# A change to a kernel

A Trainium2 kernel in raw Bass. Each change is traced through the code before it is run; then its result is given, and at the end why.

## The inputs

From the reference program:

~~~python
kernel_name = 'mk_lm_tower_d4_tok_ids256_r4_b9722d'
~~~

The reference program's inputs, by name, type and shape:

~~~text
x: int32 [4, 512]
mask_BSS_b0_1: bool [4, 512, 512]
fside_BSS_rel_dist: float32 [4, 512, 512]
L0_tok_atom_embed: float32 [100, 64]
L0_tok_neighbor_embed: float32 [100, 64]
L0_tok_w_rd: float32 [64]
L0_tok_w1: float32 [128, 64]
L0_tok_b1: float32 [64]
L0_tok_gamma: float32 [64]
L0_tok_beta: float32 [64]
L0_tok_w2: float32 [64, 64]
L0_tok_b2: float32 [64]
L0_attn_Wks: float32 [8, 64, 32]
L0_attn_Wqs: float32 [8, 64, 32]
L0_attn_Wvs: float32 [8, 64, 64]
L0_attn_Wo: float32 [8, 64, 64]
L0_ffn_gate_w: float32 [64, 16]
L0_ffn_gate_b: float32 [16]
L0_ffn_w1: float32 [16, 64, 128]
L0_ffn_b1: float32 [16, 128]
L0_ffn_w2: float32 [16, 128, 64]
L0_ffn_b2: float32 [16, 64]
L0_ffn_gamma: float32 [64]
L0_ffn_beta: float32 [64]
L1_attn_Wq: float32 [64, 64]
L1_attn_Wk: float32 [64, 64]
L1_attn_Wv: float32 [64, 64]
L1_ffn_W_gat: float32 [64, 16]
L1_ffn_att_src: float32 [4, 4]
L1_ffn_att_dst: float32 [4, 4]
L1_ffn_b_gat: float32 [16]
L1_ffn_ln_gamma: float32 [16]
L1_ffn_ln_beta: float32 [16]
L1_ffn_W1: float32 [4, 64, 128]
L1_ffn_b1: float32 [4, 128]
L1_ffn_W2: float32 [4, 128, 64]
L1_ffn_b2: float32 [4, 64]
L1_ffn_edge_index: int32 [2, 262144]
L2_attn_W_qkv: float32 [192, 64]
L2_attn_b_qkv: float32 [192]
L2_attn_kln_w: float32 [16, 1, 4]
L2_attn_kln_b: float32 [16, 1, 4]
L2_attn_vln_w: float32 [16, 1, 4]
L2_attn_vln_b: float32 [16, 1, 4]
L2_attn_W_proj: float32 [64, 64]
L2_attn_b_proj: float32 [64]
L2_ffn_router_w: float32 [8, 64]
L2_ffn_w1: float32 [8, 64, 64]
L2_ffn_b1: float32 [8, 64]
L2_ffn_w2: float32 [8, 64, 64]
L2_ffn_b2: float32 [8, 64]
L3_attn_Q: float32 [8, 32, 64]
L3_attn_K: float32 [8, 32, 64]
L3_attn_VO: float32 [8, 64, 64]
L3_ffn_ln1_w: float32 [64]
L3_ffn_ln2_w: float32 [64]
L3_ffn_wq: float32 [64, 64]
L3_ffn_wk: float32 [32, 64]
L3_ffn_wv: float32 [32, 64]
L3_ffn_wo: float32 [64, 64]
L3_ffn_router_w: float32 [8, 64]
L3_ffn_w1: float32 [8, 170, 64]
L3_ffn_w2: float32 [8, 64, 170]
L3_ffn_w3: float32 [8, 170, 64]
~~~

## The kernel

This version passes the check below. Parts that the changes do not touch are left out, as marked.

~~~python
from contextlib import ExitStack, contextmanager, nullcontext
import numpy as np
import concourse.bass as bass
from concourse import mybir
F32 = mybir.dt.float32
BF16 = mybir.dt.bfloat16
I32 = mybir.dt.int32
F8 = mybir.dt.float8e5
U8 = mybir.dt.uint8
U32 = mybir.dt.uint32
ALU = mybir.AluOpType
ACT = mybir.ActivationFunctionType
AX = mybir.AxisListType
P = 128
B, S, D = 4, 512, 64
NT = B * S // P
TB = S // P
N = B * S
# ... lines 19 to 25 left out
        self.sem = ctx.enter_context(nc.semaphore(name))
# ... lines 27 to 33 left out
    def at(self, k):
        return self.i * self.per + (self.start + k) if self.per else self.start + k
def bc(ap, axis, n):
    shape = list(ap.shape)
    shape.insert(axis, n)
    return ap.unsqueeze(axis).to_broadcast(shape)
# ... lines 40 to 42 left out
    at = {}
    a = 0
    for n, w in CONSTS.items():
        at[n] = out[:, a:a + w]
# ... lines 47 to 77 left out
def _program(nc, T, out, ctx):
# ... lines 79 to 86 left out
    PS = ctx.enter_context(nc.psum_tensor("PS", [P, 8, 512], F32))
# ... lines 88 to 106 left out
    H = sb("H", [P, NT, D])
    X = sb("X", [P, NT, D])
    XT2 = sb("XT2", [P, N])
# ... lines 110 to 114 left out
    C, a = {}, 0
    for n, w in CONSTS.items():
        C[n] = Cc[:, a:a + w]
        a += w
    W = {}
    KEYS, EDGE = 2176, 6144
    late = sb("late", [P, KEYS + EDGE])
# ... lines 122 to 124 left out
    for group, a, end in ((last_weights, 0, KEYS), (late_weights, KEYS, KEYS + EDGE)):
        for n in group:
            rows, cols = T["w_" + n].shape
# ... lines 128 to 138 left out
    def transposed(src, dst, width=D):
# ... lines 140 to 151 left out
            def _(eng):
                pe, act, _, _ = tallies()
                for c in range(4):
                    eng.wait_ge(tensor_done.sem, pe.at(4 * c + 4))
                    nc.scalar.copy(dst[:, c * 512:(c + 1) * 512], PS[0:width, c, :]).then_inc(act.up(), 1)
    def normalised(src, dst, eps=LN_EPS, center=True, gamma=None, beta=None, turned=None, act_fn=None, eps_out=None):
# ... lines 158 to 183 left out
            def _(eng):
                _, act, dve, _ = tallies()
                eng.wait_ge(vector_done.sem, dve.at(3 + 3 * center))
                nc.scalar.activation(st[:, 3, :], st[:, 2, :], ACT.Sqrt).then_inc(act.up(), 1)
                if act_fn is not None:
                    eng.wait_ge(vector_done.sem, dve.at(n))
                    nc.scalar.activation(dst[:], dst[:], act_fn).then_inc(act.up(), 1)
        if turned is not None:
            transposed(dst, turned, turned.shape[0])
    def projected(srcs, width, dst, bias=None, add=None):
# ... lines 194 to 197 left out
            def _(eng):
                pe, _, _, _ = tallies()
                for t in range(NT):
                    o = PS[:, t // per_bank, (t % per_bank) * width:(t % per_bank + 1) * width]
                    for j, (s, w) in enumerate(srcs):
                        ins = nc.tensor.matmul(o, s[:, t * P:(t + 1) * P], w(t) if callable(w) else w, start=(j == 0), stop=(j == len(srcs) - 1))
                    ins.then_inc(pe.up(), 1)
# ... lines 205 to 220 left out
            def _(eng):
                _, _, dve, _ = tallies()
                nc.vector.tensor_tensor(dst[:], x[:], y[:], ALU.add).then_inc(dve.up(), 1)
    arena = sb("arena", [P, 16384])
    def part(at, shape, dt=F32, rows=P):
# ... lines 226 to 233 left out
    identh = sb("identh", [P, P], BF16)
    causalh = sb("causalh", [P, P], BF16)
# ... lines 236 to 268 left out
    heads_added = Signal(ctx, nc, "heads_added")
    last_added = Signal(ctx, nc, "last_heads_added")
    def softmax_attention(nh, G, batch, project, vo_src, vo_of, values, dst, scale, entered, ones=1.0, causal=False, rope=None, after=None, weights=None):
        hr = P // nh
        NPAIR = nh // 2
        NV = vo_src.shape[-1] // D
        steps = [(g, c) for g in range(G) for c in range(TB)]
        U = len(steps)
        PU = 2 if rope else 1
        ahead = TB + 1
# ... lines 279 to 308 left out
        base = {x: x.count for x in (vo_turned, vo_ready, xo_ready, proj_done, roped, qk_ready, rows_done, max_done, split_done, max_turned, max_ready, cols_done,
                                     exp_done, later_zeroed, mixed, ctx_ready, heads_out, norm_step, heads_normed, heads_added, last_added)}
        at = lambda signal, k: base[signal] + k + 1
# ... lines 312 to 334 left out
        with nc.Block() as block:
            @block.tensor
            def _(eng):
# ... lines 338 to 351 left out
                def proj(g):
# ... lines 353 to 360 left out
                def rows(s):
# ... lines 362 to 490 left out
                    nc.scalar.copy(MT[:, g % 2, :], PSh[:, bank(("T", g, 0)), 0:S]).then_inc(max_ready.sem, 1)
# ... lines 492 to 524 left out
            def _(eng):
# ... lines 526 to 529 left out
                v.tensor_scalar(VO[:, :, D:D + 1].rearrange("p a b -> p (a b)"), C["last"].to_broadcast([P, 4]), ones, None, ALU.mult).then_inc(vo_ready.sem, 1)
                eng.wait_ge(vo_turned.sem, at(vo_turned, 0))
                nv = max(NV // 2, 1)
# ... lines 533 to 633 left out
            def _(eng):
# ... lines 635 to 639 left out
                def outs(g):
                    for p in range(NPAIR):
                        n = g * NPAIR + p
                        eng.wait_ge(heads_normed.sem, at(heads_normed, n))
                        for j in range(2):
# ... lines 645 to 648 left out
                            nc.gpsimd.tensor_tensor(y, y, ON[:, n % 2, j, :].rearrange("p (c d) -> p c d", d=D), ALU.add).then_inc(heads_added.sem, 1)
                def values_out(b):
                    rows = slice(b * TB, (b + 1) * TB)
                    entered.normed(eng, b)
                    nc.gpsimd.tensor_copy(XO[:, rows], values[:, rows]).then_inc(xo_ready.sem, 1)
                    eng.wait_ge(xo_ready.sem, at(xo_ready, 2 * b + 2))
                    nc.gpsimd.memset(XO[:, rows, D - 1:D], 1.0).then_inc(xo_ready.sem, 1)
# ... lines 656 to 668 left out
                for s, (g, c) in enumerate(steps):
                    if rope and c == 2 and g + 2 < G:
                        turned_pairs(g + 2)
                    if c == 1 and g >= 1:
# ... lines 673 to 680 stand in the diff
                          (max_done, U * NPAIR), (split_done, 5 * G), (max_turned, G), (max_ready, G), (cols_done, U * NPAIR), (exp_done, U * NPAIR), (later_zeroed, U * NPAIR if causal else 0),
                          (mixed, G * NPAIR), (ctx_ready, G * NPAIR), (heads_out, G * NPAIR), (norm_step, G * NPAIR), (heads_normed, G * NPAIR),
                          (heads_added, 2 * (G - 1) * NPAIR), (last_added, 2 * NPAIR)):
# ... lines 684 to 688 left out
    turned = Signal(ctx, nc, "keys_turned")
    keys_ready = Signal(ctx, nc, "keys_ready")
    diag_done = Signal(ctx, nc, "diag_done")
    masked = Signal(ctx, nc, "masked")
# ... lines 693 to 699 stand in the diff
                best_of = drafted[:, 16 * r + 8 * k:16 * r + 8 * k + 8]
                if r or k:
                    eng.wait_ge(dblock.sem, 4 * r + 2 * k)
# ... lines 703 to 708 stand in the diff
            if g >= 1:
# ... lines 710 to 715 left out
        base = {x: x.count for x in (vo_turned, vo_ready, xo_ready, proj_done, elu_part, qk_ready, diag_done, masked, turned, keys_ready, state_done, state_ready,
                                     mixed, ctx_ready, heads_out, norm_step, heads_normed, heads_added, last_added)}
        at = lambda signal, k: base[signal] + k + 1
# ... lines 719 to 721 left out
        NV = vo_src.shape[-1] // D
# ... lines 723 to 731 left out
        with nc.Block() as block:
            @block.sync
            def _(eng):
                for n in LATE:
                    eng.dma_start(W[n][:], held(n)).then_inc(late_in.sem, 16)
            @block.tensor
            def _(eng):
# ... lines 739 to 744 left out
                def proj(g):
# ... lines 746 to 851 left out
            def _(eng):
# ... lines 853 to 855 left out
                v.tensor_copy(VO[:, :, D:D + 1].rearrange("p a b -> p (a b)"), C["last"].to_broadcast([P, 4])).then_inc(vo_ready.sem, 1)
# ... lines 857 to 863 left out
                def outs(g):
                    for p in range(2):
# ... lines 866 to 871 left out
                        v.tensor_scalar(oden[:], o[:, :, :, D], eps, None, ALU.add).then_inc(norm_step.sem, 1)
# ... lines 873 to 875 left out
                        if n >= 2:
                            eng.wait_ge(heads_added.sem, at(heads_added, 2 * (n - 2) + 1))
# ... lines 878 to 880 left out
                        if g == G - 1:
                            eng.wait_ge(heads_normed.sem, at(heads_normed, n))
                            eng.wait_ge(heads_added.sem, at(heads_added, 4 * G - 5))
# ... lines 884 to 890 left out
                for g in range(G):
                    for p in range(2):
# ... lines 893 to 903 stand in the diff
                nc.gpsimd.tensor_copy(XO[:], values[:]).then_inc(xo_ready.sem, 1)
                eng.wait_ge(xo_ready.sem, at(xo_ready, 0))
                nc.gpsimd.memset(XO[:, :, D - 1:D], 1.0).then_inc(xo_ready.sem, 1)
                for n in range(2 * G - 2):
                    eng.wait_ge(heads_normed.sem, at(heads_normed, n))
                    for j in range(2):
                        b = batch(n // 2, j)
                        if 2 * n + j >= 1:
# ... lines 912 to 917 stand in the diff
                          (heads_normed, 2 * G), (heads_added, 4 * G - 4), (last_added, 4)):
# ... lines 919 to 922 left out
            def _(eng):
                pe, _, _, _ = tallies()
                for n, (l, r) in enumerate(pairs):
                    ins = nc.tensor.matmul(PS[0:D, 0, n * D:(n + 1) * D], l, r, start=True, stop=True)
                ins.then_inc(pe.up(), 1)
            @block.scalar
            def _(eng):
                pe, act, _, _ = tallies()
                eng.wait_ge(tensor_done.sem, pe.at(1))
                nc.scalar.copy(dst[:, 0:len(pairs) * D], PS[0:D, 0, 0:len(pairs) * D]).then_inc(act.up(), 1)
    pickh = sb("pickh", [P, 16], BF16)
    b2h = sb("b2h", [48, 3, 3, D], BF16)
    b2rest = sb("b2rest", [48, 3, D])
    L16 = sb("L16", [P, NT, 16])
# ... lines 937 to 951 left out
    turned_done = Signal(ctx, nc, "turned_done")
    hidden_done = Signal(ctx, nc, "hidden_done")
    mixed_done = Signal(ctx, nc, "mixed_done")
    gated_done = Signal(ctx, nc, "gated_done")
    out_copied = Signal(ctx, nc, "out_copied")
    out_added = Signal(ctx, nc, "out_added")
    def experts(E, T, rows, w1, w2, act_fn, gate, base, dst, b1=None, w3=None, b2=None, store=False, aside=None, block=None, entered=None, between=None, after=None):
        tiles = [(b, i) for b in range(B) for i in range(T)]
        U = len(tiles)
        u0, g0, d0, t0 = up_done.count, gates_done.count, down_done.count, turned_done.count
        h0, m0, k0, c0, a0 = hidden_done.count, mixed_done.count, gated_done.count, out_copied.count, out_added.count
        RU = 2 if w3 else 3
        RG = 2 if w3 else 3
# ... lines 965 to 970 left out
        with nullcontext(block) as block:
            if aside is not None:
                @block.gpsimd
                def _(eng):
                    eng.wait_ge(gates_copied.sem, entered["quarter_copied"] + 2)
                    eng.wait_ge(gates_cast.sem, entered["quarter_copied"] + 2)
                    aside(eng)
# ... lines 978 to 980 left out
                def _(eng):
                    for q in range(B - 1):
                        for i in range(len(after.norms)):
                            after.centre(eng, q, i)
                            after.apply(eng, q, i)
            if store:
                @block.sync
                def _(eng):
                    for b in range(B):
                        eng.wait_ge(out_added.sem, a0 + b + 1)
                        eng.dma_start(out[b].rearrange("(t p) d -> p t d", p=P), dst[:, b * TB:(b + 1) * TB, :]).then_inc(written.sem, 16)
                    eng.wait_ge(written.sem, 16 * B)
            @block.tensor
            def _(eng):
# ... lines 995 to 1005 left out
                def gates(n):
# ... lines 1007 to 1078 left out
            def _(eng):
                for n in range(U + LAG + 2):
                    if n < U:
                        eng.wait_ge(hidden_done.sem, h0 + n + 1)
                        if w3:
# ... lines 1084 to 1086 left out
                            nc.vector.tensor_tensor(HM[0:rows, n % 2, :], ha, PS[0:rows, w3_bank(n), :], ALU.mult).then_inc(mixed_done.sem, 1)
# ... lines 1088 to 1094 left out
                        nc.vector.tensor_tensor(HG[0:rows, n % 4, :], ha, PS[0:rows, gate_bank(n), :], ALU.mult).then_inc(gated_done.sem, 1)
                        if n == 1:
                            entered["last_gates_out"]()
                        if between is not None:
                            between(eng, n)
                    if LAG + 1 <= n < U + LAG + 1 and tiles[n - LAG - 1][1] == T - 1:
                        b = tiles[n - LAG - 1][0]
                        y = slice(b * TB, (b + 1) * TB)
                        eng.wait_ge(turned_done.sem, t0 + b + 1)
                        nc.vector.tensor_tensor(dst[:, y, :], PS[:, out_bank(b), 0:TB * D].rearrange("p (t d) -> p t d", d=D), base[:, y, :], ALU.add).then_inc(out_added.sem, 1)
                    if after is not None and n > LAG + T:
                        q, k = divmod(n - LAG - 1 - T, T)
                        if q < B - 1:
                            if k == 0:
                                eng.wait_ge(out_added.sem, a0 + q + 1)
                                after.sums(eng, q, 0)
# ... lines 1111 to 1168 left out
    def features(w, srcs_T, dst, scale=None, bias=None):
        rows = dst.shape[0]
        with stage(pe=4, act=4) as (block, tallies):
            @block.tensor
            def _(eng):
                pe, _, _, _ = tallies()
                for c in range(4):
                    terms = w(c) if callable(w) else [(w, srcs_T[:, c * S:(c + 1) * S])]
                    for j, (l, r) in enumerate(terms):
                        ins = nc.tensor.matmul(PS[0:rows, c, :], l, r, start=(j == 0), stop=(j == len(terms) - 1))
                    ins.then_inc(pe.up(), 1)
            @block.scalar
            def _(eng):
                pe, act, _, _ = tallies()
                for c in range(4):
                    eng.wait_ge(tensor_done.sem, pe.at(c + 1))
                    nc.scalar.activation(dst[:, c * S:(c + 1) * S], PS[0:rows, c, :], ACT.Identity,
                                         bias=0.0 if bias is None else bias, scale=1.0 if scale is None else scale).then_inc(act.up(), 1)
# ... lines 1187 to 1193 left out
    Y = sb("Y", [P, NT, D])
    R = sb("R", [P, NT, D])
    KVm = sb("KVm", [D, B, D])
    MV = sb("MV", [D, 8 * D])
    notident = sb("notident", [P, P])
    w = lambda n: W["w_" + n][:]
    row = lambda n: W["r_" + n][:]
    NF = XT
# ... lines 1202 to 1296 left out
                v.tensor_copy(causalh[:], C["causal"]).then_inc(made.sem, 1)
# ... lines 1298 to 1520 left out
    one_gate = lambda e: [(slice(0, P), picked(e, P))]
    norm_steps = [Signal(ctx, nc, "norm_steps_q%d" % q) for q in range(4)]
# ... lines 1523 to 1537 left out
    class Norm:
        def __init__(self, src, dst, eps=LN_EPS, center=True, gamma=None, beta=None, plus=None):
            self.src, self.dst, self.eps, self.center, self.gamma, self.beta, self.plus = src, dst, eps, center, gamma, beta, plus
            self.done = (5 if center else 3) + (gamma is not None) + (beta is not None)
            self.steps = self.done + (plus is not None)
    class Entering:
        def __init__(self, norms):
            self.norms = norms
        def opened(self):
            self.base = [x.count for x in norm_steps]
            self.begins, n = [], 0
            for m in self.norms:
                self.begins.append(n)
                self.ready = n + (8 if m.center else 5) + (m.gamma is not None) + (m.beta is not None)
                n = self.ready + (m.plus is not None)
            for x in norm_steps:
                x.count += n
        def received(self):
            self.t0, self.x0 = tiles_turned.count, turned_copied.count
        def begin(self, eng, q, i):
            if self.begins[i]:
                eng.wait_ge(norm_steps[q].sem, self.base[q] + self.begins[i])
            return self.norms[i], self.base[q] + self.begins[i], slice(q * TB, (q + 1) * TB)
        def sums(self, eng, q, i):
            m, n, tq = self.begin(eng, q, i)
            if not m.center:
                return
            nc.vector.reduce_sum(st[:, 0, tq], m.src[:, tq], axis=AX.X).then_inc(norm_steps[q].sem, 1)
            eng.wait_ge(norm_steps[q].sem, n + 1)
            nc.vector.tensor_scalar(st[:, 1, tq], st[:, 0, tq], -1.0 / D, None, ALU.mult).then_inc(norm_steps[q].sem, 1)
        def centre(self, eng, q, i):
            m, n, tq = self.begin(eng, q, i)
            x = m.src[:, tq]
            if m.center:
                x = tA[:, tq]
                eng.wait_ge(norm_steps[q].sem, n + 2)
                nc.gpsimd.tensor_tensor(x, m.src[:, tq], bc(st[:, 1, tq], 2, D), ALU.add).then_inc(norm_steps[q].sem, 1)
                n += 3
                eng.wait_ge(norm_steps[q].sem, n)
            nc.gpsimd.tensor_tensor(tB[:, tq], x, x, ALU.mult).then_inc(norm_steps[q].sem, 1)
        def root(self, eng, q, i):
            m, n, tq = self.begin(eng, q, i)
            n += 4 if m.center else 1
            eng.wait_ge(norm_steps[q].sem, n)
            nc.vector.reduce_sum(st[:, 2, tq], tB[:, tq], axis=AX.X).then_inc(norm_steps[q].sem, 1)
            eng.wait_ge(norm_steps[q].sem, n + 1)
            nc.vector.tensor_scalar(st[:, 2, tq], st[:, 2, tq], 1.0 / D, m.eps, ALU.mult, ALU.add).then_inc(norm_steps[q].sem, 1)
        def apply(self, eng, q, i):
# ... lines 1586 to 1588 left out
            eng.wait_ge(norm_steps[q].sem, n)
            v.tensor_tensor(st[:, 3, tq], st[:, 2, tq], C["power"], ALU.pow).then_inc(norm_steps[q].sem, 1)
            n += 1
            eng.wait_ge(norm_steps[q].sem, n)
            v.tensor_tensor(m.dst[:, tq], tA[:, tq] if m.center else m.src[:, tq], bc(st[:, 3, tq], 2, D), ALU.mult).then_inc(norm_steps[q].sem, 1)
            for by, op in ((m.gamma, ALU.mult), (m.beta, ALU.add)):
                if by is not None:
                    n += 1
                    eng.wait_ge(norm_steps[q].sem, n)
                    v.tensor_tensor(m.dst[:, tq], m.dst[:, tq], bc(by, 1, TB), op).then_inc(norm_steps[q].sem, 1)
            if m.plus is not None:
                eng.wait_ge(norm_steps[q].sem, n + 1)
                to, l, r = m.plus
                v.tensor_tensor(to[:, tq], l[:, tq], r[:, tq], ALU.add).then_inc(norm_steps[q].sem, 1)
        def normed(self, eng, q):
            eng.wait_ge(norm_steps[q].sem, self.base[q] + self.ready)
        def copied(self, q):
            return self.x0 + q + 1
        def turn(self, eng, q, a):
            self.normed(eng, q)
            x = self.norms[-1].dst
            for t in range(TB):
                for r in range(2):
                    ins = nc.tensor.matmul(PS[r * D:(r + 1) * D, a, t * P:(t + 1) * P], x[:, q * TB + t, :], ident, start=True, stop=True, skip_group_check=bool(r))
            ins.then_inc(tiles_turned.sem, 1)
# ... lines 1614 to 1621 stand in the diff
        gv, ga = [s.count for s in gate_steps], [s.count for s in gate_exps]
        p0, c0 = products_done.count, products_copied.count
# ... lines 1624 to 1636 stand in the diff
                    aside(eng)
            if late:
                @block.sync
                def _(eng):
                    eng.wait_ge(late_in.sem, 16 * len(LATE))
            @block.vector
            def _(eng):
                v = nc.vector
                def norm(m, i, q):
                    own, tq = norm_steps[q], quarter(q)
                    base = nv[q] + first[norms.index(m)]
                    root = na[q] + 2 * norms.index(m)
                    x = m.src[:, tq]
                    if i or base > nv[q]:
                        eng.wait_ge(own.sem, base + i)
# ... lines 1652 to 1656 left out
                    elif k == 2:
                        eng.wait_ge(norm_roots[q].sem, root + 1)
                        v.reduce_sum(st[:, 2, tq], tB[:, tq], axis=AX.X).then_inc(own.sem, 1)
                    elif k == 3:
                        eng.wait_ge(norm_roots[q].sem, root + 2)
                        v.reciprocal(st[:, 3, tq], st[:, 3, tq]).then_inc(own.sem, 1)
                    elif k == 4:
                        v.tensor_tensor(m.dst[:, tq], tA[:, tq] if m.center else x, bc(st[:, 3, tq], 2, D), ALU.mult).then_inc(own.sem, 1)
                    elif k == 5 and m.gamma is not None:
                        v.tensor_tensor(m.dst[:, tq], m.dst[:, tq], bc(m.gamma, 1, TB), ALU.mult).then_inc(own.sem, 1)
# ... lines 1667 to 1671 left out
                def projection(h):
                    eng.wait_ge(quarter_projected.sem, q0 + (2 * h + 2 if single else 4))
                    for j, (_, width, dst, bias) in enumerate(proj):
# ... lines 1675 to 1678 left out
                            v.tensor_copy(d, p).then_inc(projection_out.sem, 1)
                        else:
# ... lines 1681 to 1686 stand in the diff
                            n = max(i for i in range(len(norms)) if first[i] <= k - q)
                            norm(norms[n], k - q - first[n], q)
                if products is not None and products[2] is not None:
                    eng.wait_ge(products_copied.sem, c0 + 1)
                    d = products[1][:, 0:len(products[0]) * D]
                    v.tensor_scalar(d, d, products[2], None, ALU.mult).then_inc(weights_scaled.sem, 1)
# ... lines 1693 to 1699 left out
                E, eps = gates
# ... lines 1701 to 1785 left out
            def _(eng):
                if norms:
                    nc.scalar.activation(idle[:, 0:1], C["eps"][:, 0:1], ACT.Sqrt).then_inc(table_set.sem, 1)
# ... lines 1789 to 1801 left out
                            nc.scalar.activation(st[:, 3, tq], st[:, 2, tq], ACT.Sqrt, bias=C["eps"][:, 0:1] if m.eps == LN_EPS else C["eps"][:, 1:2], scale=1.0 / D).then_inc(norm_roots[q].sem, 1)
                if products is not None:
                    eng.wait_ge(products_done.sem, p0 + 1)
                    nc.scalar.copy(products[1][:, 0:len(products[0]) * D], PS[0:D, 7, 0:len(products[0]) * D]).then_inc(products_copied.sem, 1)
                if gates is not None:
                    nc.scalar.activation(idle[:, 1:2], C["eps"][:, 0:1], ACT.Exp).then_inc(table_set.sem, 1)
                if turned is not None:
                    for q in range(4):
                        eng.wait_ge(tiles_turned.sem, t0 + q + 1)
                        nc.scalar.copy(turned[:, q * S:(q + 1) * S], PS[0:rows, q, :]).then_inc(turned_copied.sem, 1)
                if gates is None:
                    return
                for h in range(2):
# ... lines 1815 to 1817 left out
                    if gates[1] is not None:
                        eng.wait_ge(gate_steps[h].sem, when[h]["rest"])
                        nc.scalar.activation(tB[:, a, 0:gates[0]], tB[:, a, 0:gates[0]], ACT.Exp).then_inc(gate_exps[h].sem, 1)
# ... lines 1821 to 1824 left out
                then["gates_out"] = gates_out
# ... lines 1826 to 1832 stand in the diff
                    ins.then_inc(tiles_turned.sem, 1)
                def project(q):
                    eng.wait_ge(turned_copied.sem, x0 + q + 1)
                    for t in range(q * TB, (q + 1) * TB):
                        for j, (w_, width, _, _) in enumerate(proj):
                            r = slice((t % 2) * D, (t % 2 + 1) * D)
                            ins = nc.tensor.matmul(PS[:, bank(j, t // 8) + t % 2, column(t) * width:(column(t) + 1) * width], turned[r, t * P:(t + 1) * P], w_[r], start=True, stop=True, skip_group_check=True)
                    ins.then_inc(quarter_projected.sem, 1)
# ... lines 1841 to 1846 stand in the diff
                    for n, (l, r) in enumerate(products[0]):
                        ins = nc.tensor.matmul(PS[0:D, 7, n * D:(n + 1) * D], l, r, start=True, stop=True)
                    ins.then_inc(products_done.sem, 1)
                long = len(norms) > 1 and norms[0].plus is not None
                for k in range(1, ready):
# ... lines 1852 to 1860 stand in the diff
                if turned is not None:
                    eng.wait_ge(turned_copied.sem, x0 + 4)
                if proj:
                    eng.wait_ge(projection_out.sem, o0 + 2 * len(proj))
# ... lines 1865 to 1878 left out
        for q in range(4):
            norm_steps[q].count += NS
            norm_roots[q].count += 2 * len(norms)
        for h in range(2):
            gate_exps[h].count += 0 if gates is None else 1 + (gates[1] is not None)
        for signal, k in ((weights_scaled, len(scales) + (products is not None and products[2] is not None)), (products_done, int(products is not None)),
# ... lines 1885 to 1900 stand in the diff
        def project(g, k, j):
            return [(slice(r * D, (r + 1) * D), w("a1_w" + "qk"[j])[r * D:(r + 1) * D], XT2[r * D:(r + 1) * D, (2 * g + r) * S:(2 * g + r + 1) * S]) for r in range(2)]
        softmax_attention(2, B // 2, lambda g, j: 2 * g + j, project, w("a1_wv"), lambda g, p: 0, X, H, 1.0, entered, ones=float(D) ** 0.5)
    C4 = 4
    HV, SV = 16, 20
# ... lines 1906 to 1946 left out
    def vector_steps(steps, waits={}):
        with stage(dve=len(steps)) as (block, tallies):
            @block.vector
            def _(eng):
                _, _, dve, _ = tallies()
                for f in steps:
                    f(nc.vector).then_inc(dve.up(), 1)
                    eng.wait_ge(vector_done.sem, dve.at(dve.k))
# ... lines 1955 to 1961 left out
    def graph_nodes():
        h4 = lambda: R[:, :, 0:16].rearrange("p t (h e) -> p t h e", e=4)
        steps = []
# ... lines 1965 to 1976 left out
            def _(eng):
                pe, _, _, _ = tallies()
                nc.tensor.matmul(PS[:, 4, 0:16 * SV], OHd[:, 1, 0, :], spread[:, 0, 0].rearrange("p h v -> p (h v)"), start=True, stop=True, skip_group_check=True).then_inc(pe.up(), 1)
            @block.scalar
            def _(eng):
                _, act, _, _ = tallies()
                nc.scalar.activation(PS[:, 0:4, 0:16 * (HV + 4)], vals[:, 0, 0, 0:1].unsqueeze(1).to_broadcast([P, 4, 16 * (HV + 4)]), ACT.Copy).then_inc(act.up(), 1)
            @block.vector
            def _(eng):
                _, _, dve, _ = tallies()
                for f in steps:
                    f(nc.vector).then_inc(dve.up(), 1)
                    eng.wait_ge(vector_done.sem, dve.at(dve.k))
# ... lines 1990 to 1992 left out
            def _(eng):
                pe, _, _, _ = tallies()
                for k in range(3):
                    ins = nc.tensor.matmul(PS[:, 7, 0:HV], identh[:, P - 1:P].to_broadcast([P, P]), tabS[:, k, :, NT - 1], start=(k == 0), stop=(k == 2))
                ins.then_inc(pe.up(), 1)
                for b in range(2):
                    ins = nc.tensor.matmul(PS[b * D:(b + 1) * D, 5, 0:NT], bins[:], C["bins"][:, b * NT:(b + 1) * NT], start=True, stop=True, skip_group_check=bool(b))
                ins.then_inc(pe.up(), 1)
            @block.vector
            def _(eng):
                pe, _, dve, _ = tallies()
                eng.wait_ge(tensor_done.sem, pe.at(1))
                nc.vector.tensor_copy(lone[:], PS[:, 7, 0:HV]).then_inc(dve.up(), 1)
                eng.wait_ge(vector_done.sem, dve.at(1))
                nc.vector.tensor_tensor(hatt[:, 0], lone[:], row("g_att_src"), ALU.mult).then_inc(dve.up(), 1)
                eng.wait_ge(tensor_done.sem, pe.at(2))
                nc.vector.tensor_copy(hits[:], PS[:, 5, 0:NT]).then_inc(dve.up(), 1)
# ... lines 2010 to 2041 left out
            def _(eng):
                pe, _, dve, _ = tallies()
                nc.tensor.transpose(PS[0:6, 5, 0:P], peak[:, 0:6], ident).then_inc(pe.up(), 1)
                eng.wait_ge(vector_done.sem, dve.at(2))
                nc.tensor.matmul(PS[:, 6, 0:6], ones8[0:6, :], peakT[0:6, 8:14], start=True, stop=True).then_inc(pe.up(), 1)
# ... lines 2047 to 2059 left out
        at = bass.ds(t * C4, C4) if not isinstance(t, int) else slice(t * C4, (t + 1) * C4)
# ... lines 2061 to 2069 left out
        at = bass.ds(i * 16, 16)
# ... lines 2071 to 2076 left out
        for k, dst in enumerate((srclo, srchi, dstlo, dsthi)):
# ... lines 2078 to 2114 left out
        at = slice(t * C4, (t + 1) * C4)
# ... lines 2116 to 2133 left out
    def graph_sums():
        def at(i, s, back, k, per):
            return i * (4 * per) + ((s - back + LAG) * per + k)
# ... lines 2137 to 2139 left out
        with nc.Block() as block:
            @block.tensor
            def _(eng):
                def f(i):
                    for s in range(4):
# ... lines 2145 to 2166 left out
                        for c in range(C4):
                            rows = slice(32 * c, 32 * c + 32)
# ... lines 2169 to 2232 left out
    def graph_end():
# ... lines 2234 to 2239 left out
        last = lambda n: PS[:, 4, 0:16 * SV].rearrange("p (t v) -> p t v", v=SV)[:, :, n]
        with nc.Block() as block:
            @block.sync
            def _(eng):
                for n in LAST:
                    eng.dma_start(W[n][:], held(n)).then_inc(last_in.sem, 16)
                eng.wait_ge(last_in.sem, 16 * len(LAST))
            @block.tensor
            def _(eng):
# ... lines 2249 to 2258 left out
                def sums(t):
# ... lines 2260 to 2266 left out
                def values(t):
# ... lines 2268 to 2275 left out
                    for c in range(C4):
                        rows = slice(32 * c, 32 * c + 32)
# ... lines 2278 to 2287 left out
            def _(eng):
                for t in range(STEPS - 1):
                    eng.wait_ge(weights_used.sem, t + 1)
                    if t >= 2:
                        eng.wait_ge(edges_summed.sem, t - 1)
                    nc.gpsimd.tensor_tensor(spread[:, t % 2], smasks[:, t % 4, :, 1].unsqueeze(3).to_broadcast([P, C4, 16, SV]),
                                            vals[:, t % 2].unsqueeze(2).to_broadcast([P, C4, 16, SV]), ALU.mult).then_inc(edges_spread.sem, 1)
# ... lines 2295 to 2309 left out
                nc.scalar.activation(idle[:, 0:1], C["eps"][:, 0:1], ACT.Sqrt).then_inc(table_set.sem, 1)
                eng.wait_ge(feature_steps.sem, 9)
                nc.scalar.activation(st[:, 2, :], s1, ACT.Sqrt, bias=C["eps"][:, 0:1], scale=1.0 / 16).then_inc(feature_root.sem, 1)
            @block.vector
            def _(eng):
# ... lines 2315 to 2399 left out
                v.tensor_tensor(feats, last(slice(0, HV)), own, ALU.add).then_inc(feature_steps.sem, 1)
                v.tensor_tensor(extra, last(slice(HV, SV)), extra, ALU.add).then_inc(feature_steps.sem, 1)
# ... lines 2402 to 2411 left out
                feat(v.tensor_tensor(feats, feats, bc(row("g_ln_gamma"), 1, NT), ALU.mult))
                eng.wait_ge(feature_root.sem, 1)
                feat(v.reciprocal(st[:, 3, :], st[:, 2, :]))
                feat(v.tensor_tensor(feats, feats, bc(st[:, 3, :], 2, 16), ALU.mult))
# ... lines 2416 to 2422 stand in the diff
        graph_lone()
        graph_lists()
        graph_sums()
        graph_end()
        then = {}
# ... lines 2428 to 2434 stand in the diff
    bkv, gkv, tkv = (part(4224 + 128 * k, [2 * D]) for k in range(3))
# ... lines 2436 to 2454 left out
    def kv_weights(eng):
# ... lines 2456 to 2469 left out
            step(v.tensor_tensor(four, four, bc(quads[:, 0], 2, 4), ALU.subtract))
# ... lines 2471 to 2478 stand in the diff
        schedule = [(k - SKEW * q, q) for k in range(LAST + SKEW * (B - 1)) for q in reversed(range(B)) if 0 <= k - SKEW * q < LAST]
# ... lines 2480 to 2549 left out
                nc.scalar.activation(idle[:, 0:1], C["eps"][:, 0:1], ACT.Gelu).then_inc(table_set.sem, 1)
# ... lines 2551 to 2559 left out
            def _(eng):
                nc.gpsimd.tensor_tensor(H[:], H[:], X[:], ALU.add).then_inc(skip_added.sem, 1)
                for q in range(B - 1):
                    z = KVC[:, quarter(q)]
                    eng.wait_ge(kv_steps[q].sem, LAST)
                    nc.gpsimd.tensor_tensor(z, z, bc(gkv, 1, TB), ALU.mult).then_inc(kv_affine[q].sem, 1)
                    eng.wait_ge(kv_affine[q].sem, 1)
                    nc.gpsimd.tensor_tensor(z, z, bc(tkv, 1, TB), ALU.add).then_inc(kv_affine[q].sem, 1)
# ... lines 2568 to 2618 left out
    def l2_ffn(after):
        then = {}
# ... lines 2621 to 2624 left out
    def l3_attn(entered, after):
        def project(g, k, j):
            b, n = divmod(g, 2)
            return [(slice(0, P), w("a3_wqk")[j * D:(j + 1) * D, n * P:(n + 1) * P], XT2[j * D:(j + 1) * D, b * S:(b + 1) * S])]
# ... lines 2629 to 2657 stand in the diff
    f = {}
    o["consts"] = constants()
# ... lines 2660 to 2667 left out
    W = {}
    R = {}
# ... lines 2670 to 2706 left out
    NF, F = 12, 114
    rows = lambda a: np.pad(a.reshape(-1, D), ((0, NF * F - 8 * 170), (0, 0))).reshape(NF, F, D)
# ... lines 2709 to 2722 left out
def kernel(**inputs):
# ... lines 2724 to 2727 left out
    T = {n: nc.dram_tensor("in_" + n, list(a.shape), mybir.dt.from_np(a.dtype), kind="ExternalInput").ap() for n, a in arrays.items()}
# ... lines 2729 to 2732 left out
~~~

## The check

Each version is built for the chip and then run in the instruction-level simulator with its race detector on. The run must end, and the outputs must be finite and agree with the reference within bounds. A version can fail by a data race, a semaphore race, a deadlock, NaN or inf, wrong values, a read of memory that it has not written, or a refusal by the build. The simulator fills memory that was never written with NaN and refuses most reads of bytes that still belong to an earlier tile.

## Change 1, to the kernel above

~~~diff
--- before.py
+++ after.py
@@ -673,8 +673,13 @@
                         outs(g - 1)
                         for q in done_with(g - 1) if after is not None else ():
                             for i in range(len(after.norms)):
+                                if i == 0:
+                                    eng.wait_ge(heads_added.sem, at(heads_added, 2 * g * NPAIR - 1))
                                 after.centre(eng, q, i)
-                                after.apply(eng, q, i)
+                                if not rope:
+                                    after.apply(eng, q, i)
+                    if after is not None and rope and c == 3 and g >= 1:
+                        after.apply(eng, g - 1, 0)
                 eng.wait_ge(heads_added.sem, at(heads_added, 2 * (G - 1) * NPAIR - 1))
         for signal, k in ((turned_copied, B), (tiles_turned, B), (products_done, int(weights is not None)), (products_copied, int(weights is not None)),
                           (weights_scaled, 0 if weights is None else 1 + len(weights["scales"])), (vo_turned, 1), (vo_ready, 3), (xo_ready, 2 + 2 * B), (proj_done, G * PU), (roped, 2 * PU * G if rope else 0), (qk_ready, 2 * G), (rows_done, U * NPAIR),
@@ -693,7 +698,7 @@
     state_done = Signal(ctx, nc, "state_done")
     state_ready = Signal(ctx, nc, "state_ready")
     elu_part = Signal(ctx, nc, "elu_part")
-    def linear_attention(G, batch, project, vo_src, vo_of, values, dst, eps):
+    def linear_attention(G, batch, project, vo_src, vo_of, values, dst, eps, after):
         def draw(eng, r):
             part_of = key[:, r * EPP // G:(r + 1) * EPP // G]
             for k in range(2):
@@ -703,6 +708,8 @@
                 nc.vector.max(best_of, part_of).then_inc(dblock.sem, 1)
                 eng.wait_ge(dblock.sem, 4 * r + 2 * k + 1)
                 nc.vector.match_replace(part_of, best_of, part_of, GONE).then_inc(dblock.sem, 1)
+        after.opened()
+        normed_at = {2 * q + 3: q for q in range(B - 1)}
         units = [("P", g, 0) for g in range(min(2, G))]
         for g in range(G):
             units += [("D", g, 0), ("D", g, 1), ("T", g, 0)]
@@ -893,11 +900,16 @@
                         a = bank(("D", g, p))
                         eng.wait_ge(diag_done.sem, at(diag_done, 2 * g + p))
                         v.tensor_tensor(AT[:, p].rearrange("p j c n -> p (j c) n"), PS[:, a:a + 2, :].rearrange("p j (c n) -> p (j c) n", n=P), bc(C["lower"], 1, 2 * TB), ALU.mult).then_inc(masked.sem, 1)
+                    if g in normed_at:
+                        after.root(eng, normed_at[g], 0)
                     if g >= 1:
                         outs(g - 1)
                     draw(eng, g)
                     if g + 2 < G:
                         elu(g + 2)
+                    if g + 1 in normed_at:
+                        eng.wait_ge(heads_added.sem, at(heads_added, 4 * g - 1))
+                        after.sums(eng, normed_at[g + 1], 0)
                 outs(G - 1)
             @block.gpsimd
             def _(eng):
@@ -912,6 +924,9 @@
                             eng.wait_ge(heads_added.sem, at(heads_added, 2 * n + j - 1))
                         y = dst[:, b * TB:(b + 1) * TB, :]
                         nc.gpsimd.tensor_tensor(y, y, ON[:, n % 2, j, :].rearrange("p (c d) -> p c d", d=D), ALU.add).then_inc(heads_added.sem, 1)
+                    if n % 4 == 3:
+                        after.centre(eng, n // 4, 0)
+                        after.apply(eng, n // 4, 0)
                 eng.wait_ge(heads_added.sem, at(heads_added, 4 * G - 5))
         for signal, k in ((vo_turned, 1), (vo_ready, 3), (xo_ready, 2), (proj_done, G), (elu_part, 4 * G), (qk_ready, 2 * G), (diag_done, 2 * G), (masked, 2 * G), (turned, G),
                           (keys_ready, G), (state_done, G), (state_ready, G), (mixed, 2 * G), (ctx_ready, 2 * G), (heads_out, 2 * G), (norm_step, 4 * G),
@@ -1614,8 +1629,11 @@
         def turned_out(self, eng, q, a):
             eng.wait_ge(tiles_turned.sem, self.t0 + q + 1)
             nc.scalar.copy(XT2[:, q * S:(q + 1) * S], PS[:, a, :]).then_inc(turned_copied.sem, 1)
-    def entry(norms=(), turned=None, proj=(), gates=None, products=None, scales=(), late=False, aside=None, block=None, then=None, beside=None):
+    def entry(norms=(), turned=None, proj=(), gates=None, products=None, scales=(), late=False, aside=None, block=None, then=None, beside=None, ahead=None):
         quarter = lambda q: slice(q * TB, (q + 1) * TB)
+        last = B - 1
+        if ahead is not None:
+            ahead.received()
         first = [sum(m.steps for m in norms[:i]) for i in range(len(norms))]
         NS = sum(m.steps for m in norms)
         nv, na = [s.count for s in norm_steps], [s.count for s in norm_roots]
@@ -1624,13 +1642,18 @@
         t0, x0, q0, o0 = tiles_turned.count, turned_copied.count, quarter_projected.count, projection_out.count
         y0, z0, w0 = quarter_gates.count, gates_copied.count, weights_scaled.count
         rows = None if turned is None else turned.shape[0]
-        out = norms[-1].dst if norms else None
+        out = norms[-1].dst if norms else ahead.norms[-1].dst if ahead is not None else None
         ready = first[-1] + norms[-1].done if norms else 0
         when = [{}, {}]
         single = len(proj) == 1
         bank = lambda j, h: 4 + 2 * (h if single else j)
         column = lambda t: t % 8 // 2 if single else t // 2
         with (nc.Block() if block is None else nullcontext(block)) as block:
+            if ahead is not None:
+                @block.gpsimd
+                def _(eng):
+                    ahead.centre(eng, last, 0)
+                    ahead.apply(eng, last, 0)
             if aside is not None:
                 @block.gpsimd
                 def _(eng):
@@ -1681,6 +1704,9 @@
                             v.tensor_tensor(d, p, bc(bc(bias, 1, 2), 1, 4), ALU.add).then_inc(projection_out.sem, 1)
                 for w_, by in scales:
                     v.tensor_scalar(w_, w_, by, None, ALU.mult).then_inc(weights_scaled.sem, 1)
+                if ahead is not None:
+                    ahead.sums(eng, last, 0)
+                    ahead.root(eng, last, 0)
                 for k in range(NS + 3):
                     for q in reversed(range(4)):
                         if 0 <= k - q < NS:
@@ -1826,7 +1852,10 @@
             @block.tensor
             def _(eng):
                 def turn(q):
-                    eng.wait_ge(norm_steps[q].sem, nv[q] + ready)
+                    if ahead is None:
+                        eng.wait_ge(norm_steps[q].sem, nv[q] + ready)
+                    else:
+                        ahead.normed(eng, q)
                     for t in range(q * TB, (q + 1) * TB):
                         for r in range(rows // D):
                             ins = nc.tensor.matmul(PS[r * D:(r + 1) * D, q, (t - q * TB) * P:(t - q * TB + 1) * P], out[:, t, :], ident, start=True, stop=True, skip_group_check=bool(r))
@@ -1841,6 +1870,8 @@
                 def dense(n):
                     for _ in range(n):
                         nc.tensor.matmul(PS[:, 6, :], identh[:], bc(identh[:], 1, TB), start=True, stop=True, skip_group_check=True)
+                if ahead is not None:
+                    dense(2)
                 if norms:
                     dense(5 if len(norms) > 1 and norms[0].plus is not None else 4)
                 if products is not None:
@@ -1852,9 +1883,15 @@
                     eng.wait_ge(norm_steps[0].sem, nv[0] + k)
                     dense(5 if long and k < ready - 1 else 3 if products is not None and not gates and len(norms) == 1 and k < ready - 1 else 1 if k == ready - 1 else 2)
                 for q in range(5):
+                    if ahead is not None and q == last:
+                        if proj:
+                            project(q - 1)
+                        for k in range(ahead.ready - 4, ahead.ready):
+                            eng.wait_ge(norm_steps[q].sem, ahead.base[q] + k)
+                            dense(2)
                     if turned is not None and q < 4:
                         turn(q)
-                    if proj and q >= 1:
+                    if proj and q >= 1 and (ahead is None or q != last):
                         project(q - 1)
                 if gates is None:
                     return
@@ -1885,16 +1922,16 @@
                           (products_copied, int(products is not None)), (tiles_turned, 4 if turned is not None else 0), (turned_copied, 4 if turned is not None else 0),
                           (table_set, bool(norms) + (gates is not None)), (quarter_projected, 4 if proj else 0), (projection_out, 2 * len(proj)), (quarter_gates, 4 if gates else 0), (gates_copied, 2 if gates else 0), (gates_cast, 2 if gates else 0)):
             signal.count += k
-    def l0_attn():
+    def l0_attn(after):
         entry([Norm(H, X)], turned=XT2[:], products=([(w("a0_wvT")[:, h * D:(h + 1) * D], w("a0_wo")[:, h * D:(h + 1) * D]) for h in range(8)], MV, None))
         def project(g, k, j):
             b, n = divmod(g, 2)
             return [(slice(0, P), w("a0_wqk")[j * D:(j + 1) * D, n * P:(n + 1) * P], XT2[j * D:(j + 1) * D, b * S:(b + 1) * S])]
-        linear_attention(2 * B, lambda g, j: g // 2, project, MV[:], lambda g, p: 2 * (g % 2) + p, X, H, 1e-9)
-    def l0_ffn(after):
+        linear_attention(2 * B, lambda g, j: g // 2, project, MV[:], lambda g, p: 2 * (g % 2) + p, X, H, 1e-9, after)
+    def l0_ffn(ahead, after):
         then = {}
         with nc.Block() as block:
-            entry([Norm(H, X)], turned=XT2[:], proj=[(w("f0_gate"), 16, L16, row("f0_gate_b"))], gates=(16, None), late=True, block=block, then=then)
+            entry(ahead=ahead, turned=XT2[:], proj=[(w("f0_gate"), 16, L16, row("f0_gate_b"))], gates=(16, None), late=True, block=block, then=then)
             experts(16, 16, P, lambda e: w("f0_w1")[:, e // 2 * P:(e // 2 + 1) * P], lambda e: w("f0_w2")[:, e * D:(e + 1) * D],
                     ACT.Relu, one_gate, X, Y, b1=lambda e: w("f0_b1")[:, e:e + 1], b2=b2h[:, 0], aside=bins_folded, between=keys_drawn, block=block, entered=then, after=after)
     def l1_attn(entered):
@@ -2416,7 +2453,7 @@
                 feat(v.reduce_sum(sg[:, 0], feats.rearrange("p t (h e) -> p t e h", e=4), axis=AX.X))
                 feat(v.scalar_tensor_tensor(out=L16[:, :, 0:4], in0=sg[:, 0], scalar=0.25, in1=bc(mean_beta, 1, NT), op0=ALU.mult, op1=ALU.add))
         table_set.count += 1
-    def l1_ffn():
+    def l1_ffn(after):
         entry([Norm(H, X)], turned=XT2[:], proj=[(w("g_w"), 16, hn, None)], aside=graph_zeros, beside=first_edges)
         graph_nodes()
         graph_peaks()
@@ -2428,7 +2465,7 @@
         with nc.Block() as block:
             entry(gates=(4, None), block=block, then=then)
             experts(4, 4, P, lambda e: w("f1_w1")[:, e // 2 * P:(e // 2 + 1) * P], lambda e: w("f1_w2")[:, e * D:(e + 1) * D],
-                    ACT.Gelu, one_gate, H, H, b1=lambda e: w("f1_b1")[:, e:e + 1], b2=b2h[:, 1], block=block, entered=then)
+                    ACT.Gelu, one_gate, H, H, b1=lambda e: w("f1_b1")[:, e:e + 1], b2=b2h[:, 1], block=block, entered=then, after=after)
     KVC = part(0, [NT, 2 * D])
     KVS = part(2048, [NT, 2 * D])
     wkv = part(4096, [2 * D])
@@ -2471,8 +2508,8 @@
         for x, names in ((gkv, ("a2_kln_w", "a2_vln_w")), (tkv, ("a2_kln_b", "a2_vln_b"))):
             for k, name in enumerate(names):
                 step(v.tensor_copy(x[:, k * D:(k + 1) * D], row(name)))
-    def l2_attn():
-        entry([Norm(H, X)], turned=XT2[:], aside=kv_weights)
+    def l2_attn(ahead):
+        entry(ahead=ahead, turned=XT2[:], aside=kv_weights)
         quarter = lambda q: slice(q * TB, (q + 1) * TB)
         four = lambda x, q: x[:, quarter(q)].rearrange("p t (g d) -> p t g d", d=4)
         SKEW, LAST = 2, 5
@@ -2629,29 +2666,32 @@
         softmax_attention(4, 2 * B, lambda g, j: g // 2, project, w("a3_vo"), lambda g, p: 2 * (g % 2) + p, X, H, 1.0 / 8.0, entered, after=after,
                           weights={"pairs": [(w("f3_wv")[:, (h // 2) * D:(h // 2 + 1) * D], w("f3_wo")[:, h * D:(h + 1) * D]) for h in range(4)], "out": MV[:, 0:4 * D], "by": w("f3_ln1")[0:D],
                                    "scales": [(w("f3_wq"), w("f3_ln1")), (w("f3_wk"), w("f3_ln1"))]})
-    def l3_ffn(entered):
+    def l3_ffn(entered, after):
         def project(g, k, j):
             return [(slice(0, P), w("f3_w" + "qk"[k])[j * D:(j + 1) * D], XT2[j * D:(j + 1) * D, g * S:(g + 1) * S])]
         softmax_attention(4, B, lambda g, j: g, project, MV[:, 0:4 * D], lambda g, p: p, R, X, 0.25, entered,
-                          causal=(causalh[:], C["lower"]), rope=(C["cos"], C["sin"]))
+                          causal=(causalh[:], C["lower"]), rope=(C["cos"], C["sin"]), after=after)
         then = {}
         with nc.Block() as block:
-            entry([Norm(X, R, eps=1e-6, center=False, gamma=row("f3_ln2"), plus=(Y, H, X))], turned=XT2[:],
+            entry(ahead=after, turned=XT2[:],
                   proj=[(w("f3_router"), 8, L16[:, :, 0:8], None)], gates=(8, 1e-9), block=block, then=then)
             F = 114
             experts(8, 12, F, lambda i: w("f3_w1")[:, i // 2 * F:(i // 2 + 1) * F], lambda i: w("f3_w2")[:, i * D:(i + 1) * D], ACT.Silu,
                     lambda i: [(slice(0, F), w("f3_spans").bitcast(BF16)[:, i * F:(i + 1) * F])], Y, Y, w3=lambda i: w("f3_w3")[:, i // 2 * F:(i // 2 + 1) * F], store=True, block=block, entered=then)
-    l0_attn()
+    to_gates = Entering([Norm(H, X)])
+    l0_attn(to_gates)
     to_attn = Entering([Norm(Y, X, gamma=row("f0_gamma"), beta=row("f0_beta"), plus=(H, H, X)), Norm(H, X)])
-    l0_ffn(to_attn)
+    l0_ffn(to_gates, to_attn)
     l1_attn(to_attn)
-    l1_ffn()
-    l2_attn()
+    to_mixing = Entering([Norm(H, X)])
+    l1_ffn(to_mixing)
+    l2_attn(to_mixing)
     to_attn = Entering([Norm(H, X)])
     l2_ffn(to_attn)
     to_causal = Entering([Norm(H, X), Norm(X, R, eps=1e-6, center=False)])
     l3_attn(to_attn, to_causal)
-    l3_ffn(to_causal)
+    to_gates = Entering([Norm(X, R, eps=1e-6, center=False, gamma=row("f3_ln2"), plus=(Y, H, X))])
+    l3_ffn(to_causal, to_gates)
 def laid_out(i):
     g = lambda n: np.asarray(i[n])
     o = {}
~~~

### Trace

1. The hunks, in diff order.
 - `softmax_attention`, GpSimd: adds a wait on `heads_added` before `after.centre`, and for rope delays `after.apply` to `c == 3`.
 - `linear_attention`: gains `after`, with `opened()` and `normed_at`. The Vector queue gets `root` and `sums`, and GpSimd gets `centre` and `apply`. They touch `st`, `tA`, `tB`, `X`, `norm_steps[0..2]`.
 - `entry`: gains `ahead`. The last quarter's norm runs on GpSimd and Vector, `turn` waits through `ahead.normed`, and new `dense(2)` calls write PSUM bank 6. `project` is reordered at q = 3.
 - Callers: `l0_attn`, `l0_ffn`, `l1_ffn`, `l2_attn`, `l3_ffn` pass Entering objects: `to_gates` (twice), `to_mixing`.

2. Does the new wait in `softmax_attention` ask for more than arrives? It is `at(heads_added, 2 * g * NPAIR - 1)`, that is base + 2·g·NPAIR. After `outs(g - 1)` there have been g·NPAIR pairs with two additions each, which is 2·g·NPAIR. For rope, G = 4 and NPAIR = 2: 4, 8, 12 at g = 1, 2, 3, against a total of 2·3·2 = 12. The counts match.

3. Rope norm counts: `center=False`, gamma, plus. The square gives 1, `root` gives 2 and 3, pow 4, multiply 5, gamma 6, plus 7. `ready` is 5 + 1 = 6 and n = 7, which is what `opened` adds. `apply` at (g, 3) serves quarters 0, 1, 2, and quarter 3 falls to `entry(ahead=after)`. The Vector side that calls `root` in `softmax_attention` is left out, as are `done_with` and any aliasing of `tB`; nothing printed speaks against them.

4. Does writing `R` in `apply` clash with `values` = `R`? `values_out(b)` copies only its own batch's rows to `XO` on the same GpSimd queue. Quarter g − 1 is rewritten after `outs(g - 1)`, whose heads depend on those values through the semaphore chain. The plus writes `Y` from `H` and `X` for a finished quarter. Only the unprinted helper lines remain open here.

5. `linear_attention`, G = 8, `normed_at` = {3: 0, 5: 1, 7: 2}. At g = 2 the Vector queue waits for `at(heads_added, 7)` = base + 8. GpSimd has added n = 0..3, two each, making 8, after `outs(0)` and `outs(1)`, both issued by then. Then `sums(0)` runs.
 GpSimd at n = 3 runs `centre(0)`, waiting norm step 2, then the square gives 4. At g = 3 `root(0)` waits 4 and gives 5, 6, then `apply` takes 7 and 8.
 Middle: g = 4 waits base + 16, n = 7. Last: g = 6 waits base + 24, n = 11. `range(2 * G - 2)` ends at 13, so quarter 2 is reached. Could it deadlock? `root(0)` comes before `outs(2)` in the Vector queue and `sums(0)` comes before `root(0)`, so GpSimd never waits for something queued behind a wait on GpSimd itself.

6. Is `X` still read when `apply` overwrites it? `XO[:]` was copied whole from `values` at the head of the same GpSimd queue, with `xo_ready` waited on, and projections read `XT2`. `H` of batch 0 is complete at base + 8, and `centre` is ordered behind it through `sums`.

7. `entry` with `norms=()`: NS = 0, `ready` = 0, so the norm loops are empty and `out` is `ahead.norms[-1].dst`. `ahead.sums(3)` then `root(3)` on Vector meet `centre(3)` and `apply(3)` on GpSimd: 1, 2 / 3, 4 / 5, 6 / 7, 8. No cycle. The Tensor waits `range(4, 8)` are 4, 5, 6, 7 of quarter 3, all reached.

8. Bank use of the new `dense(2)`: `nc.tensor.matmul(PS[:, 6, :], identh[:], bc(identh[:], 1, TB), start=True, ...)` writes all 512 columns of bank 6. Can a projection still be held there? `bank = lambda j, h: 4 + 2 * (h if single else j)`. In `l0_ffn` proj has one entry, so `single` is true and h = 1 gives bank 6 (plus `t % 2`, so 6 and 7).
 Running the new loop by hand:
 - q = 0: `turn(0)`.
 - q = 1: `turn(1)`, `project(0)`, t = 0..3, banks 4, 5.
 - q = 2: `turn(2)`, `project(1)`, t = 4..7, t // 8 = 0, banks 4, 5.
 - q = 3: `project(2)` first, t = 8..11, t // 8 = 1. t = 8 and t = 10 go to bank 6 at columns 0:16 and 16:32, t = 9 and 11 to bank 7. Then four rounds of wait and `dense(2)` write bank 6, columns 0:512. Then `turn(3)`, with `project(2)` not repeated.
 - q = 4: `project(3)`, t = 12..15; in bank 6 only columns 32:64.

9. Is anything reading bank 6 before the overwrite? `projection(h)` waits `q0 + (2 * h + 2 if single else 4)`, which for h = 1 is q0 + 4 and comes only after `project(3)`. So the reader always sees the dense result for t = 8 and t = 10. With `start=True` data are overwritten: the Trainium skill's PSUM page says such a matmul clears the bits and overwrites its output, and that TensorE's PSUM writes land in issue order. So this is no race; it is a determined overwrite.

10. What stands there? `identh` transposed times repeated `identh` is the identity, so columns 0:32 hold a 1 on the diagonal for partitions 0..31 and zeros elsewhere. Gate logits for 256 tokens of batch 2 become bias plus that pattern. They are finite, and they choose and weight experts wrongly in `l0_ffn`. `l3_ffn` has the same shape: one proj of width 8, where t = 8 and 10 fill bank 6 columns 0:16, again erased just before the output stage. `l2_attn` has no proj, so its dense calls are harmless. The first `dense(2)`, before the loop, precedes every projection.

11. Other places: `l1_ffn` passes `after` to `experts`, where the norm of `H` waits `out_added` before `sums`. Its remaining lines are left out. Operands of the GpSimd norm are SBUF only.

12. Weighing: handshakes, counts and orders close as far as printed. The overwrite of two projected tiles in bank 6 happens on every schedule, twice in the network, with finite values and proper ordering. The forecast is wrong values in the output for batch 2, seen when compared with the reference.

Verdict before the run: it gives wrong values (chance of passing: 4 in 100).

### Result

The version failed with a data race.

~~~text
RaceCondition: Single-core race (core 0)
READ(Y) without proper synchronization with prior op WRITE(Y) which is Pool instruction #344, but this READ is only synchronized with Pool instructions through #343.
Prior Instruction I-11315 :  PL TensorTensor wait:S[norm_steps_q3]>=78 out=[dt.float32@Y_set+768:[[1024, 128], [1, 256]]] in=[dt.float32@H_set+768:[[1024, 128], [1, 256]], dt.float32@X_set+768:[[1024, 128], [1, 256]]] op=AluOpType.add  update:S[norm_steps_q3]++1
Current Instruction I-12483 : DVE TensorTensor wait:S[turned_done]>=16 out=[dt.float32@Y_set+768:[[1024, 128], [1, 256]]] in=[dt.float32@PS_set+3584:[[4096, 128], [1, 256]], dt.float32@Y_set+768:[[1024, 128], [1, 256]]] op=AluOpType.add  update:S[out_added]++1
~~~

## Trying a fix

The Vector addition reads and rewrites quarter 3 of `Y` in `experts`; `Y` is both `base` and `dst` in `l3_ffn`. Pool #344 is the `plus` addition of `ahead.apply`. Its wait for 78 is base + 6, so the base is 72 and its own increment gives 79. `turn(3)` waits through `ahead.normed` only for `ready`, 78, which the gamma multiply, Pool #343, supplies. Everything that reaches Vector through TensorE therefore stops at #343. The change moved this norm to GpSimd with `entry(ahead=after, ...)` but carried over no wait for the last increment. Vector must wait for base + `ready` + 1; after `ahead.root` it is ahead of every expert addition and no step of the norm lies behind it. Steps 8 to 10 also hold: the looped `dense(2)` erases projections in bank 6, so it needs another bank, here `last`, which `turn(3)` overwrites next.

~~~diff
--- before.py
+++ after.py
@@ -1708,4 +1708,6 @@
                     ahead.sums(eng, last, 0)
                     ahead.root(eng, last, 0)
+                    if ahead.norms[-1].plus is not None:
+                        eng.wait_ge(norm_steps[last].sem, ahead.base[last] + ahead.ready + 1)
                 for k in range(NS + 3):
                     for q in reversed(range(4)):
@@ -1868,7 +1870,7 @@
                             ins = nc.tensor.matmul(PS[:, bank(j, t // 8) + t % 2, column(t) * width:(column(t) + 1) * width], turned[r, t * P:(t + 1) * P], w_[r], start=True, stop=True, skip_group_check=True)
                     ins.then_inc(quarter_projected.sem, 1)
-                def dense(n):
+                def dense(n, a=6):
                     for _ in range(n):
-                        nc.tensor.matmul(PS[:, 6, :], identh[:], bc(identh[:], 1, TB), start=True, stop=True, skip_group_check=True)
+                        nc.tensor.matmul(PS[:, a, :], identh[:], bc(identh[:], 1, TB), start=True, stop=True, skip_group_check=True)
                 if ahead is not None:
                     dense(2)
@@ -1889,5 +1891,5 @@
                         for k in range(ahead.ready - 4, ahead.ready):
                             eng.wait_ge(norm_steps[q].sem, ahead.base[q] + k)
-                            dense(2)
+                            dense(2, last)
                     if turned is not None and q < 4:
                         turn(q)
~~~

Vector waits for 79 before any expert addition, so Pool #344 is covered. GpSimd needs only `sums` and `root`, both earlier in the Vector queue, so no cycle arises, and the total of 7 increments allows the count. Bank 3 holds nothing yet in `entry`; `turn(3)` rewrites it with `start=True` before ScalarE copies it, so batch 2 keeps its gate logits. The left-out lines and any later fault in the last block remain the risk, a modest one. Chance of passing: 87 in 100.

The patched version passed the check.

The run confirms that the wait for 79 clears the reported race and that the outputs agree; on a chip the patched version was not run. The patch cures the fault, and its placement gives up overlap: Vector also holds its projections until GpSimd's gamma multiply and `plus` add are done. Another place is before batch 3's addition in `experts`. The move to bank 3 was not tested alone.

## Why change 1 failed

The deciding rule is the message's, and the Trainium skill's architecture page says the same: engines run in parallel and order only through semaphores. In a chain of compute steps such as this norm's, each waiting for the one before, a count that stops one increment early orders every step before the last and not the last.

Before the change the norm's printed multiplies ran in `entry`'s Vector queue, the reader's own. The branch for `plus` is left out, so what ordered that addition is likely a wait in the same queue.

On a chip nothing orders the pair either. The read comes after 48 expert tiles, so the add has likely landed long before. Harm is possible by rule, and whether it would occur is not run.

The trace in hindsight. Step 3 had the deciding numbers: "`ready` is 5 + 1 = 6 and n = 7". No step asked who waits for the seventh. Step 4 dealt with the write to `Y` for a finished quarter but never followed quarter 3 to its reader. Step 5 closed with a false reason: `centre(0)` does wait for `sums(0)`, which is queued behind a wait on `heads_added`. There is no deadlock because GpSimd made those 8 additions before it reached `centre(0)`. Step 7 ran only the centred norm without plus. Its Tensor waits 4 to 7 do not hold for `l3_ffn`, where `range(ahead.ready - 4, ahead.ready)` gives 2 to 5. Step 12 then took the handshakes as closed as far as printed. The `normed` wait, the `plus` add in `apply`, the `Y, Y` passed to `experts` and the read of `base[:, y, :]` behind `turned_done` would have shown the gap.

The bank 6 overwrite of steps 8 to 10 stands by the code. Its wrong values were never seen, because the race was reported first and the patched version mended both faults at once. Step 9 rightly ruled out a race on bank 6, but step 12 forecast wrong values alone, with no search for a race on `Y`.

To carry over. When a multi-step norm moves to another engine, compare the count its consumers wait for with the last increment, and follow each trailing side output, such as the `plus` add into `Y`, to its reader in every quarter.
